# A change to a kernel

A Trainium2 kernel in Tile. Each change is traced through the code before it is run; then its result is given, and at the end why.

## The inputs

From the reference program:

~~~python
kernel_name = 'mk_conv_attn_hybrid_d2_conv_nchw256_1e4387'
~~~

The reference program's inputs, by name, type and shape:

~~~text
x: float32 [4, 256, 64, 64]
L0_conv_w_off: float32 [27, 256, 3, 3]
L0_conv_b_off: float32 [27]
L0_conv_w_conv: float32 [256, 256, 3, 3]
L1_attn_gamma: float32 [256]
L1_attn_beta: float32 [256]
L1_attn_Wq: float32 [256, 256]
L1_attn_Wk: float32 [256, 256]
L1_attn_Wv: float32 [256, 256]
L1_attn_Wg: float32 [256, 256]
L1_attn_bg: float32 [256]
L1_attn_Wo: float32 [256, 256]
L1_attn_bo: float32 [256]
L1_ffn_router_w: float32 [8, 256]
L1_ffn_w1: float32 [8, 256, 256]
L1_ffn_b1: float32 [8, 256]
L1_ffn_w2: float32 [8, 256, 256]
L1_ffn_b2: float32 [8, 256]
~~~

## The kernel

This version passes the check below. Parts that the changes do not touch are left out, as marked.

~~~python
import math
from contextlib import ExitStack
import concourse.bass as bass
import concourse.tile as tile
from concourse import mybir
from concourse.masks import make_identity
from concourse._compat import with_exitstack
F32 = mybir.dt.float32
I32 = mybir.dt.int32
AF = mybir.ActivationFunctionType
ALU = mybir.AluOpType
AX = mybir.AxisListType
PSUM = bass.MemoryType.PSUM
DRAM = bass.MemoryType.DRAM
P = 128
B, C, H, W = 4, 256, 64, 64
HW = H * W
NCH = C // P
K2 = 9
NR = HW // P
# ... lines 21 to 24 left out
NE = 8
BLK = 512
NT = BLK // P
RB = BLK // W
STEPS = NR * K2
NGB = 8
AHEAD = NGB + 1
LOAD_AHEAD = 6
FIRST = 32
PERIOD = 22
# ... lines 35 to 44 stand in the diff
def conv_attn_moe_kernel(
    ctx: ExitStack,
    tc: tile.TileContext,
    x: bass.AP,
    w_off: bass.AP,
    b_off: bass.AP,
    w_conv: bass.AP,
    gamma: bass.AP,
    beta: bass.AP,
    wq: bass.AP,
    wk: bass.AP,
    wv: bass.AP,
    wg: bass.AP,
    bg: bass.AP,
    wo: bass.AP,
    bo: bass.AP,
    router_w: bass.AP,
    w1: bass.AP,
    b1: bass.AP,
    w2: bass.AP,
    b2: bass.AP,
    out: bass.AP,
):
    nc = tc.nc
    V, S, T, G = nc.vector, nc.scalar, nc.tensor, nc.gpsimd
    const = ctx.enter_context(tc.tile_pool(name="const", bufs=1))
    dram = ctx.enter_context(tc.tile_pool(name="dram", bufs=1, space=DRAM))
    ident = const.tile([P, P], F32, name="ident")
# ... lines 73 to 75 left out
    def block_diagonal(pool, name, size, value):
# ... lines 77 to 79 left out
        G.affine_select(
            out=mv, in_=mv, compare_op=ALU.is_ge, fill=0.0, base=0,
            pattern=[[-size, P // size], [0, size]], channel_multiplier=1,
        )
        G.affine_select(
            out=mv, in_=mv, compare_op=ALU.is_ge, fill=0.0, base=size - 1,
            pattern=[[size, P // size], [0, size]], channel_multiplier=-1,
# ... lines 87 to 90 left out
        with nc.allow_non_contiguous_dma(reason="a small vector, one element per partition"):
# ... lines 92 to 96 left out
    def load_weight(pool, ap, name):
        t = pool.tile([P, NCH, ap.shape[1]], F32, name=name)
        nc.sync.dma_start(t, ap.rearrange("(ch p) o -> p ch o", p=P))
        return t
    issued = []
    def in_turn(ins, others):
        for other in others:
            tc.add_manual_dep(
                ins.ins, other.ins.name,
                mybir.DependencyInfo(mybir.DependencyClass.NoSync, mybir.DependencyReason.DATA),
                reason="order of issue",
            )
# ... lines 109 to 117 left out
    def layernorm(pool, dst, src, name, twice=False):
# ... lines 119 to 130 left out
    t1 = [
        [dram.tile([BLK, C], F32, name=f"t1_{b}_{j}") for j in range(NBLK)]
        for b in range(B)
    ]
    with ExitStack() as actx:
# ... lines 136 to 143 left out
        ps_tp = actx.enter_context(tc.tile_pool(name="ps_tp", bufs=4, space=PSUM))
        ps_om = actx.enter_context(tc.tile_pool(name="ps_om", bufs=2, space=PSUM))
# ... lines 146 to 161 left out
        for ch in range(NCH):
# ... lines 163 to 201 left out
        def pieces(b):
# ... lines 203 to 216 left out
            def group_of(src):
                pm.append(ps_om.tile([P, NCH], F32, name=f"pm{b}_{len(pm)}", tag="om"))
# ... lines 219 to 224 left out
            def shift():
                V.scalar_tensor_tensor(nb, gm, -1.0, rs, ALU.mult, ALU.mult)
# ... lines 227 to 243 left out
            def block(q):
# ... lines 245 to 247 left out
                def norm(ch):
# ... lines 249 to 256 left out
                    S.activation(
                        t["xs"][:, ch, lo - y0 : hi - y0], xrv[:, ch, lo:hi], AF.Identity,
                        bias=nb[:, ch : ch + 1], scale=rs[:, ch : ch + 1],
                    )
                def turn(i):
                    xc = t["xs"][:, :, 1 : RB + 1].rearrange("p ch y x -> p ch (y x)")
                    t["tp"] = ps_tp.tile([P, C], F32, name=f"tpx{b}_{q}_{i}", tag="tp")
# ... lines 264 to 294 left out
                def shifted(kj):
                    ps = slice(kj * QUAD, (kj + 1) * QUAD)
                    to = slice(max(0, 1 - kj), W - max(0, kj - 1))
# ... lines 298 to 312 left out
                at = n + q * PERIOD
# ... lines 314 to 337 left out
            def placed():
                V.tensor_tensor(
                    tmp("pos", "pos"),
                    om[:, :, : 2 * K2].rearrange("p r (k two) -> p two r k", two=2),
                    grid, ALU.add,
                )
# ... lines 344 to 411 left out
        def turned(n):
            s = ss.pop(n)
            tps[n] = ps_tp.tile([P, C], F32, name=f"tps{n}", tag="tp")
            for ch in range(NCH):
                T.transpose(
                    tps[n][:, ch * P : (ch + 1) * P], s[:, ch * P : (ch + 1) * P], ident
                )
# ... lines 419 to 447 left out
        order = {nc.vector.engine, nc.scalar.engine, nc.tensor.engine, nc.gpsimd.engine}
        with tc.manual_schedule(engines=order):
# ... lines 450 to 456 left out
            for n in range(total + 2):
                b, at = divmod(n + LOAD_AHEAD, STEPS)
# ... lines 459 to 479 left out
    state = [
        [state_pool.tile([P, BLK * C // P], F32, name=f"st{b}_{j}") for j in range(NBLK)]
        for b in range(B)
# ... lines 483 to 485 left out
    def token_major(b, j):
        return state[b][j].rearrange("p (t c) -> p t c", c=C)
    def transpose_in(psum_pool, src, name):
        for ch in range(NCH):
            tp = psum_pool.tile([P, BLK], F32, name=f"{name}_{ch}", tag="tp")
            for i in range(NT):
                T.transpose(
                    tp[:, i * P : (i + 1) * P], src[:, i, ch * P : (ch + 1) * P], ident
                )
            yield ch, tp
    att_pool = ctx.enter_context(tc.tile_pool(name="att", bufs=1))
    att = att_pool.tile([P, NCH, B, B], F32, name="att")
    def project(psum_pool, w, src, ch, name):
        ps = psum_pool.tile([P, BLK], F32, name=name, tag="mm")
        for ci in range(NCH):
            T.matmul(
                ps, w[:, ci, ch * P : (ch + 1) * P], src[:, ci, :],
# ... lines 503 to 508 stand in the diff
        bs = bctx.enter_context(tc.tile_pool(name="b_s", bufs=2))
        bqk = bctx.enter_context(tc.tile_pool(name="b_qk", bufs=2 * B + 3))
        ps_tp = bctx.enter_context(tc.tile_pool(name="ps_tpb", bufs=3, space=PSUM))
        ps_mm = bctx.enter_context(tc.tile_pool(name="ps_mmb", bufs=4, space=PSUM))
# ... lines 513 to 518 stand in the diff
            for b in range(B):
                t = bt.tile([P, NT, C], F32, name=f"bt{b}_{j}", tag="t")
                nc.sync.dma_start(t, t1[b][j].rearrange("(t p) c -> p t c", p=P))
                layernorm(bs, t, t, f"l1_{b}_{j}", twice=True)
                mn = channel_major(b, j)
                for ch, tp in transpose_in(ps_tp, t, f"tpb{b}_{j}"):
                    S.activation(
                        mn[:, ch, :], tp, AF.Identity,
                        scale=gamma_c[:, ch : ch + 1], bias=beta_c[:, ch : ch + 1],
                    )
                q = bqk.tile([P, NCH, BLK], F32, name=f"q{b}_{j}", tag="qk")
                k = bqk.tile([P, NCH, BLK], F32, name=f"k{b}_{j}", tag="qk")
                for w, dst, n in ((wq_sb, q, "q"), (wk_sb, k, "k")):
                    for ch in range(NCH):
                        S.copy(dst[:, ch, :], project(ps_mm, w, mn, ch, f"p{n}{b}_{j}_{ch}"))
                qs.append(q)
                ks.append(k)
            for s_ in range(B):
                for t_ in range(B):
                    for ch in range(NCH):
                        junk = bs.tile([P, BLK], F32, name=f"junk{s_}{t_}{ch}_{j}", tag="junk")
                        V.scalar_tensor_tensor(
                            junk, qs[s_][:, ch, :], 1.0, ks[t_][:, ch, :],
                            ALU.mult, ALU.mult,
                            accum_out=parts[:, ch, s_ * B + t_, j : j + 1],
                        )
        per_ch = bw.tile([P, NCH, B * B], F32, name="per_ch")
        V.tensor_reduce(per_ch, parts, AX.X, ALU.add)
        pl = ps_mm.tile([P, NCH * B * B], F32, name="pl", tag="mm")
        T.matmul(pl, head_sum, per_ch.rearrange("p ch n -> p (ch n)"), start=True, stop=True)
        rows = NCH * B
        lg = bw.tile([P, rows, B], F32, name="lg")
        V.tensor_scalar(lg, pl.rearrange("p (r t) -> p r t", t=B), ATT_SCALE, None, ALU.mult)
        mx = bw.tile([P, rows], F32, name="mx")
        V.tensor_reduce(mx, lg, AX.X, ALU.max)
        V.tensor_tensor(
            lg, lg, mx.unsqueeze(2).to_broadcast([P, rows, B]), ALU.subtract
        )
        S.activation(lg, lg, AF.Exp)
        V.tensor_reduce(mx, lg, AX.X, ALU.add)
        V.reciprocal(mx, mx)
        V.tensor_tensor(
# ... lines 561 to 568 stand in the diff
    G.iota(rank_i, pattern=[[-1, NE]], base=NE, channel_multiplier=0)
    rank = route_pool.tile([P, NE], F32, name="rank")
    V.tensor_copy(rank, rank_i)
    base0_i = route_pool.tile([P, NE], I32, name="base0_i")
    G.iota(base0_i, pattern=[[CAP, NE]], base=0, channel_multiplier=0)
    base0 = route_pool.tile([P, NE], F32, name="base0")
# ... lines 575 to 588 stand in the diff
    place_i = route_pool.tile([P, NT], I32, name="place_i")
    G.iota(place_i, pattern=[[1, NT]], base=0, channel_multiplier=NT)
# ... lines 591 to 596 stand in the diff
        return ap.unsqueeze(1).to_broadcast([P, NG, NE])
    def first_max(pool, lg, name, which):
        m = pool.tile([P, NG], F32, name=f"m{which}_{name}", tag=f"top_m{which}")
        V.tensor_reduce(m, lg, AX.X, ALU.max)
        oh = pool.tile([P, NG, NE], F32, name=f"oh{which}_{name}", tag=f"top_oh{which}", bufs=1)
        V.tensor_tensor(oh, lg, over_experts(m), ALU.is_equal)
        V.tensor_tensor(oh, oh, over_tiles(rank), ALU.mult)
        mr = pool.tile([P, NG], F32, name=f"mr{which}_{name}", tag=f"top_mr{which}")
# ... lines 605 to 626 stand in the diff
                    os_[j, s_] = bt.tile(
                        [P, NCH, BLK], F32, name=f"mix{s_}_{j}", tag="o", bufs=B
                    )
            for ch in range(NCH):
                pv = project(ps_mm, wv_sb, channel_major(t_, j), ch, f"pv{t_}_{j}_{ch}")
                for s_ in range(B):
                    o, a = os_[j, s_][:, ch, :], att[:, ch, s_, t_ : t_ + 1]
                    if t_ == 0:
                        S.activation(o, pv, AF.Copy, scale=a)
                    else:
                        V.scalar_tensor_tensor(o, pv, a, o, ALU.mult, ALU.add)
        def gate(j, b):
            g = gs[j, b] = bt.tile([P, NCH, BLK], F32, name=f"gate{b}_{j}", tag="g")
            for ch in range(NCH):
                S.activation(
                    g[:, ch, :],
                    project(ps_mm, wg_sb, channel_major(b, j), ch, f"pg{b}_{j}_{ch}"),
                    AF.Sigmoid, bias=bg_c[:, ch : ch + 1],
                )
# ... lines 646 to 652 stand in the diff
                )
                V.tensor_tensor(t, t, bo_sb.unsqueeze(1).to_broadcast([P, 2, C]), ALU.add)
        def gated(j, b):
            o, g = os_[j, b], gs.pop((j, b))
            for ch in range(NCH):
                V.tensor_tensor(o[:, ch, :], o[:, ch, :], g[:, ch, :], ALU.mult)
        def output(j, b):
            o = os_.pop((j, b))
            for i in range(0, NT, 2):
                po = ps_mm.tile([P, 2, C], F32, name=f"po{b}_{j}_{i}", tag="mm")
                pos_[j, b, i] = po
                for n in range(2):
                    for ch in range(NCH):
                        T.matmul(
# ... lines 667 to 669 left out
        def added(j, b):
            t2 = token_major(b, j)
            for i in range(0, NT, 2):
                V.tensor_tensor(
                    t2[:, i : i + 2, :], pos_.pop((j, b, i)), ts.pop((j, b, i)), ALU.add
                )
        def stats(j, b):
            t2 = token_major(b, j)
            st = bs.tile([P, NT, V.BN_STATS_DIM], F32, name=f"l3st{b}_{j}", tag="ln_st")
            mv = bs.tile([P, NT, V.BN_AGGR_DIM], F32, name=f"l3mv{b}_{j}", tag="ln_mv")
            for i in range(NT):
                V.bn_stats(st[:, i, :], t2[:, i, :])
                V.bn_aggr(mv[:, i, :], st[:, i, :])
            r = rstd_of(bs, mv[:, :, 1], NT, f"l3_{b}_{j}")
            in_turn(issued[-1], scattered)
            scattered.clear()
            lns[j, b] = r, mv
        def shift(j, b):
            r, mv = lns[j, b]
            nb = bs.tile([P, NT], F32, name=f"l3nb{b}_{j}", tag="ln_nb")
            V.scalar_tensor_tensor(nb, mv[:, :, 0], -1.0, r, ALU.mult, ALU.mult)
# ... lines 691 to 697 stand in the diff
            r, nb = lns.pop((j, b))
            for i in range(NT):
                S.activation(
                    u[:, i, :C], t2[:, i, :], AF.Identity,
# ... lines 702 to 708 stand in the diff
            uT = uTs.pop((j, b))
            pr = ps_s.tile([NE, BLK], F32, name=f"pr{b}_{j}", tag="small")
            for ch in range(NCH):
                T.matmul(
                    pr, rw_sb[:, ch, :], uT[:, ch, :], start=(ch == 0), stop=(ch == NCH - 1),
                )
            lTs[j, b] = bs.tile([NE, BLK], F32, name=f"lT{b}_{j}", tag="lT", bufs=1)
            S.copy(lTs[j, b], pr)
        def logits_back(j, b):
            lT = lTs.pop((j, b))
            if b == 0:
                pls[j] = ps_s.tile([P, NG, NE], F32, name=f"pl{j}", tag="pl")
            for i in range(NT):
                T.transpose(
                    pls[j][:, b * NT + i, :], lT[:, i * P : (i + 1) * P], ident[:NE, :NE]
                )
        picked = {}
        def pick(j):
            lg = bs.tile([P, NG, NE], F32, name=f"lg{j}", tag="lg", bufs=1)
            V.tensor_copy(lg, pls.pop(j))
            m1, oh1, mr1 = first_max(bs, lg, f"{j}", 1)
            V.scalar_tensor_tensor(lg, oh1, -3.0e38, lg, ALU.mult, ALU.add)
            m2, oh2, _ = first_max(bs, lg, f"{j}", 2)
            dl = bs.tile([P, NG], F32, name=f"dl{j}", tag="dl")
            V.tensor_tensor(dl, m1, m2, ALU.subtract)
            S.activation(gates[:, j, 0], dl, AF.Sigmoid)
            S.activation(gates[:, j, 1], dl, AF.Sigmoid, scale=-1.0)
            for b in range(B):
                S.copy(us[j, b][:, :, C + 1], mr1[:, b * NT : (b + 1) * NT])
            c = bs.tile([P, NE, NG], F32, name=f"c{j}", tag="c", bufs=1)
            V.tensor_tensor(c.rearrange("p e n -> p n e"), oh1, oh2, ALU.add)
            upto = bs.tile([P, NE, NG], F32, name=f"upto{j}", tag="upto", bufs=1)
            V.tensor_tensor_scan(
                upto.rearrange("p e n -> p (e n)"),
                same_expert.rearrange("p e n -> p (e n)"),
                c.rearrange("p e n -> p (e n)"), 0.0, ALU.mult, ALU.add,
            )
            picked[j] = c, upto, oh1, oh2
        def count(j):
            c, upto, oh1, oh2 = picked[j]
            pp = ps_s.tile([P, NE * NG + NE], F32, name=f"pp{j}", tag="small")
            of_tiles = pp[:, : NE * NG]
            T.matmul(of_tiles, ones, upto.rearrange("p e n -> p (e n)"), start=True, stop=False)
            T.matmul(
                of_tiles, not_earlier, c.rearrange("p e n -> p (e n)"), start=False, stop=True
            )
            T.matmul(pp[:, NE * NG :], ones, upto[:, :, NG - 1], start=True, stop=True)
            picked[j] = pp, oh1, oh2
        waiting = []
# ... lines 758 to 764 stand in the diff
                ALU.add,
            )
            after = bs.tile([P, NE], F32, name=f"base{j}", tag="base")
            V.tensor_tensor(after, pp[:, NE * NG :], base, ALU.add)
            bases[j] = after
            slots = bs.tile([P, 2, NG], I32, name=f"slots{j}", tag="slots")
            for k, oh in enumerate((oh1, oh2)):
                V.tensor_tensor(oh, oh, pos, ALU.mult)
# ... lines 773 to 784 stand in the diff
                in_turn(s, issued[-1:])
                scattered.append(s)
                tc.declare_no_dep(s.ins, group="scatter", reason="disjoint rows")
                tc.add_to_no_dep_group("scatter", s.ins)
        def block(j):
            now, last = j < NBLK, j > 0
            if last:
                turned(j - 1, 2)
            if now:
                value(j, 0)
                residual(j, 0)
            if last:
                logits(j - 1, 2)
                shift(j - 1, 3)
                normed(j - 1, 3)
            if now:
                residual(j, 1)
                value(j, 1)
            if last:
                turned(j - 1, 3)
                logits_back(j - 1, 2)
            if now:
                value(j, 2)
            if last:
                logits(j - 1, 3)
            if now:
                gate(j, 0)
            if last:
                logits_back(j - 1, 3)
# ... lines 814 to 818 left out
                output(j, 0)
            if last:
                pick(j - 1)
            if now:
                gate(j, 2)
            if last:
                count(j - 1)
            if now:
                added(j, 0)
                stats(j, 0)
                gated(j, 2)
                output(j, 1)
            if last:
                placed(j - 1)
            if now:
                scatter(4)
                shift(j, 0)
                normed(j, 0)
                gate(j, 3)
                added(j, 1)
                stats(j, 1)
                scatter(4)
                output(j, 2)
                residual(j, 2)
                gated(j, 3)
                shift(j, 1)
                turned(j, 0)
                logits(j, 0)
                normed(j, 1)
                output(j, 3)
                added(j, 2)
                stats(j, 2)
                scatter(8)
                turned(j, 1)
                logits_back(j, 0)
                residual(j, 3)
                logits(j, 1)
                added(j, 3)
                shift(j, 2)
                normed(j, 2)
# ... lines 859 to 1034 stand in the diff
    from concourse.bass_utils import run_bass_kernel_spmd
    a = {n: np.asarray(v) for n, v in inputs.items()}
    laid = {
        "x": a["x"],
        "w_off": a["L0_conv_w_off"].transpose(1, 2, 3, 0).reshape(C, K2, NOFF),
        "b_off": a["L0_conv_b_off"],
        "w_conv": a["L0_conv_w_conv"].transpose(1, 2, 3, 0).reshape(C, K2, C),
        "gamma": a["L1_attn_gamma"],
        "beta": a["L1_attn_beta"],
        "wq": a["L1_attn_Wq"],
# ... lines 1045 to 1050 left out
        "router_w": a["L1_ffn_router_w"].T,
        "w1": a["L1_ffn_w1"],
        "b1": a["L1_ffn_b1"].T,
        "w2": a["L1_ffn_w2"],
# ... lines 1055 to 1058 left out
    for name, v in laid.items():
        v = np.ascontiguousarray(v)
        arrays[f"in_{name}"] = v
        args.append(
            nc.dram_tensor(f"in_{name}", v.shape, mybir.dt.from_np(v.dtype), kind="ExternalInput").ap()
        )
    args.append(nc.dram_tensor("out_0", (B, C, H, W), F32, kind="ExternalOutput").ap())
# ... lines 1066 to 1069 left out
~~~

## The check

Each version is built for the chip and then run in the instruction-level simulator with its race detector on. The run must end, and the outputs must be finite and agree with the reference within bounds. A version can fail by a data race, a semaphore race, a deadlock, NaN or inf, wrong values, a read of memory that it has not written, or a refusal by the build. The simulator fills memory that was never written with NaN and refuses most reads of bytes that still belong to an earlier tile. Tile gives a tile its slot at its first write; tiles of one tag take their slots in the order in which the code first writes them, while other ready work may be reordered; a deadlock over slots is found when the kernel is built. The race detector takes semaphore waits and drains, with what follows from them, as order. Queue order serves between TensorE's matmuls and transposes, except in the row-tile case below; on another engine it does not order a compute instruction's write after an earlier compute instruction's read, whatever the distance. It also counts as data races, when nothing orders them, two engines on one PSUM bank and 32-partition quadrant, reads included; two matmuls from different row tiles of one tiling mode into one bank and quadrant; and two Pool instructions in which different Q7 cores both read or both write the same 16 partitions, the cores being counted from each operand's start partition. A wait on an engine's compute instruction covers its earlier compute instructions. Most reads of SBUF or PSUM bytes last written under another tensor's name are refused, padding included.

## Change 1, to the kernel above

~~~diff
--- before.py
+++ after.py
@@ -35,10 +35,15 @@
 NBLK = HW // BLK
 GROUP = 8
 EPS = 1e-5
-TOK = B * HW
-CAP = TOK + BLK
-NTILE = (2 * TOK + NE * (BLK - 1)) // BLK
+HALVES = 2
+HB = NBLK // HALVES
+TOK = B * HB * BLK
+TB = 256
+NTB = TB // P
+CAP = TOK + TB
+NTILE = (2 * TOK + NE * (TB - 1)) // TB
 NG = B * NT
+WROW = 4 * C + 2 + C
 ROW = C + 4
 ATT_SCALE = 1.0 / math.sqrt(DHEAD) / math.sqrt(HW)
 @with_exitstack
@@ -503,6 +508,7 @@
                 start=(ci == 0), stop=(ci == NCH - 1),
             )
         return ps
+    experts = dram.tile([NE, P, WROW], F32, name="experts")
     with ExitStack() as bctx:
         bw = bctx.enter_context(tc.tile_pool(name="b_w", bufs=1))
         bt = bctx.enter_context(tc.tile_pool(name="b_t", bufs=3))
@@ -513,6 +519,20 @@
         wq_sb = load_weight(bw, wq, "wq_sb")
         wk_sb = load_weight(bw, wk, "wk_sb")
         head_sum = block_diagonal(bw, "head_sum", DHEAD, 1.0)
+        for e in range(NE):
+            for n, w in enumerate((w1, w2)):
+                nc.sync.dma_start(
+                    experts[e, :, n * 2 * C : (n + 1) * 2 * C].rearrange(
+                        "p (ch o) -> p ch o", ch=NCH
+                    ),
+                    w[e].rearrange("(ch p) o -> p ch o", p=P),
+                )
+            with nc.allow_non_contiguous_dma(reason="a small vector, one element per partition"):
+                nc.sync.dma_start(
+                    experts[e, :, 4 * C : 4 * C + 2],
+                    b1.rearrange("(ch p) e -> p ch e", p=P)[:, :, e],
+                )
+            nc.sync.dma_start(experts[e, :, 4 * C + 2 :], b2[e].partition_broadcast(P))
         parts = bw.tile([P, NCH, B * B, NBLK], F32, name="parts")
         for j in range(NBLK):
             qs, ks = [], []
@@ -561,8 +581,8 @@
             att.rearrange("p ch s t -> p (ch s) t"), lg,
             mx.unsqueeze(2).to_broadcast([P, rows, B]), ALU.mult,
         )
-    xs_rows = dram.tile([NE * CAP + BLK, ROW], F32, name="xs_rows")
-    ys_rows = dram.tile([2 * TOK, C], F32, name="ys_rows")
+    xs_rows = [dram.tile([NE * CAP + TB, ROW], F32, name=f"xs_rows{g}") for g in range(HALVES)]
+    ys_rows = [dram.tile([2 * TOK, C], F32, name=f"ys_rows{g}") for g in range(HALVES)]
     route_pool = ctx.enter_context(tc.tile_pool(name="route", bufs=1))
     gates = route_pool.tile([P, NBLK, 2, NG], F32, name="gates")
     rank_i = route_pool.tile([P, NE], I32, name="rank_i")
@@ -575,14 +595,12 @@
     V.tensor_copy(base0, base0_i)
     ones = route_pool.tile([P, P], F32, name="ones")
     G.memset(ones, 1.0)
-    earlier = route_pool.tile([P, P], F32, name="earlier")
-    G.memset(earlier, 1.0)
+    not_earlier = route_pool.tile([P, P], F32, name="not_earlier")
+    G.memset(not_earlier, -1.0)
     G.affine_select(
-        out=earlier, in_=earlier, compare_op=ALU.is_gt, fill=0.0, base=0,
-        pattern=[[1, P]], channel_multiplier=-1,
+        out=not_earlier, in_=not_earlier, compare_op=ALU.is_ge, fill=0.0, base=0,
+        pattern=[[-1, P]], channel_multiplier=1,
     )
-    not_earlier = route_pool.tile([P, P], F32, name="not_earlier")
-    V.tensor_tensor(not_earlier, earlier, ones, ALU.subtract)
     same_expert = route_pool.tile([P, NE, NG], F32, name="same_expert")
     G.memset(same_expert, 1.0)
     G.memset(same_expert[:, :, 0:1], 0.0)
@@ -591,6 +609,9 @@
     place = route_pool.tile([P, NT, ROW - C], F32, name="place")
     G.memset(place, 0.0)
     V.tensor_copy(place[:, :, 0], place_i)
+    no_row = route_pool.tile([P, ROW], F32, name="no_row")
+    G.memset(no_row, 0.0)
+    G.memset(no_row[:, C : C + 1], float(TOK))
     def over_experts(ap):
         return ap.unsqueeze(2).to_broadcast([P, NG, NE])
     def over_tiles(ap):
@@ -605,22 +626,21 @@
         V.tensor_reduce(mr, oh, AX.X, ALU.max)
         V.tensor_tensor(oh, oh, over_experts(mr), ALU.is_equal)
         return m, oh, mr
+    bu = ctx.enter_context(tc.tile_pool(name="d_u", bufs=B + 2))
+    bs = ctx.enter_context(tc.tile_pool(name="d_s", bufs=2))
+    ps_mm = ctx.enter_context(tc.tile_pool(name="ps_mmd", bufs=4, space=PSUM))
+    ps_tp = ctx.enter_context(tc.tile_pool(name="ps_tpd", bufs=2, space=PSUM))
+    ps_s = ctx.enter_context(tc.tile_pool(name="ps_sd", bufs=1, space=PSUM))
+    rw_sb = load_weight(route_pool, router_w, "rw_sb")
     with ExitStack() as bctx:
         bw = bctx.enter_context(tc.tile_pool(name="d_w", bufs=1))
         bt = bctx.enter_context(tc.tile_pool(name="d_t", bufs=2))
-        bu = bctx.enter_context(tc.tile_pool(name="d_u", bufs=B + 2))
-        bs = bctx.enter_context(tc.tile_pool(name="d_s", bufs=2))
-        ps_mm = bctx.enter_context(tc.tile_pool(name="ps_mmd", bufs=4, space=PSUM))
-        ps_tp = bctx.enter_context(tc.tile_pool(name="ps_tpd", bufs=2, space=PSUM))
-        ps_s = bctx.enter_context(tc.tile_pool(name="ps_sd", bufs=1, space=PSUM))
         wv_sb = load_weight(bw, wv, "wv_sb")
         wg_sb = load_weight(bw, wg, "wg_sb")
         wo_sb = load_weight(bw, wo, "wo_sb")
-        rw_sb = load_weight(bw, router_w, "rw_sb")
         bo_sb = bw.tile([P, C], F32, name="bo_sb")
         nc.sync.dma_start(bo_sb, bo.partition_broadcast(P))
         ts, gs, os_, pos_, lns, us, uTs, lTs, pls, bases = {}, {}, {}, {}, {}, {}, {}, {}, {}, {}
-        bases[-1] = base0
         def value(j, t_):
             if t_ == 0:
                 for s_ in range(B):
@@ -646,7 +666,7 @@
         def residual(j, b):
             for i in range(0, NT, 2):
                 t = ts[j, b, i] = bt.tile(
-                    [P, 2, C], F32, name=f"dt{b}_{j}_{i}", tag="t", bufs=4
+                    [P, 2, C], F32, name=f"dt{b}_{j}_{i}", tag="t", bufs=3
                 )
                 nc.sync.dma_start(
                     t, t1[b][j][i * P : (i + 2) * P].rearrange("(t p) c -> p t c", p=P)
@@ -691,7 +711,7 @@
             lns[j, b] = r, nb
             u = us[j, b] = bu.tile([P, NT, ROW], F32, name=f"u{b}_{j}", tag="u")
             V.tensor_scalar(
-                u[:, :, C:], place, float((b * NBLK + j) * BLK), None, ALU.add
+                u[:, :, C:], place, float((b * HB + j % HB) * BLK), None, ALU.add
             )
         def normed(j, b):
             t2, u = token_major(b, j), us[j, b]
@@ -702,7 +722,7 @@
                     bias=nb[:, i : i + 1], scale=r[:, i : i + 1],
                 )
         def turned(j, b):
-            uT = uTs[j, b] = bt.tile([P, NCH, BLK], F32, name=f"uT{b}_{j}", tag="uT", bufs=1)
+            uT = uTs[j, b] = bs.tile([P, NCH, BLK], F32, name=f"uT{b}_{j}", tag="uT", bufs=1)
             for ch, tp in transpose_in(ps_tp, us[j, b], f"tpu{b}_{j}"):
                 S.copy(uT[:, ch, :], tp)
         def logits(j, b):
@@ -758,7 +778,7 @@
         scattered = []
         def placed(j):
             pp, oh1, oh2 = picked.pop(j)
-            base = bases[j - 1]
+            base = bases[j - 1] if j % HB else base0
             pos = bs.tile([P, NG, NE], F32, name=f"pos{j}", tag="lg", bufs=1)
             V.tensor_tensor(
                 pos, pp[:, : NE * NG].rearrange("p (e n) -> p n e", n=NG), over_tiles(base),
@@ -773,12 +793,15 @@
                 row = bs.tile([P, NG], F32, name=f"row{j}_{k}", tag="row")
                 V.tensor_reduce(row, oh, AX.X, ALU.add)
                 V.tensor_copy(slots[:, k], row)
-            waiting.extend((us[j, n // NT], slots, n, k) for n in range(NG) for k in range(2))
+            waiting.extend(
+                (us[j, n // NT], slots, n, k, xs_rows[j // HB])
+                for n in range(NG) for k in range(2)
+            )
         def scatter(most):
             for _ in range(min(most, len(waiting))):
-                u, slots, n, k = waiting.pop(0)
+                u, slots, n, k, rows_ = waiting.pop(0)
                 s = G.indirect_dma_start(
-                    out=xs_rows,
+                    out=rows_,
                     out_offset=bass.IndirectOffsetOnAxis(ap=slots[:, k, n : n + 1], axis=0),
                     in_=u[:, n % NT, :], in_offset=None,
                 )
@@ -859,176 +882,234 @@
                 stats(j, 3)
                 logits_back(j, 1)
             scatter(len(waiting))
+        plans = {}
+        def plan(g):
+            base = bases[(g + 1) * HB - 1]
+            ends = route_pool.tile([P, NE], I32, name=f"ends{g}")
+            V.tensor_copy(ends, base)
+            nt = route_pool.tile([P, NE], I32, name=f"nt{g}")
+            V.tensor_tensor(base, base, base0, ALU.subtract)
+            V.tensor_scalar(base, base, float(TB - 1), None, ALU.add)
+            V.tensor_copy(nt, base)
+            V.tensor_single_scalar(nt, nt, TB.bit_length() - 1, ALU.arith_shift_right)
+            ntf = route_pool.tile([P, NE], F32, name=f"ntf{g}")
+            V.tensor_copy(ntf, nt)
+            yield
+            cum = route_pool.tile([P, NE], F32, name=f"cum{g}")
+            V.tensor_copy(cum[:, 0:1], ntf[:, 0:1])
+            for e in range(1, NE):
+                V.tensor_tensor(
+                    cum[:, e : e + 1], cum[:, e - 1 : e], ntf[:, e : e + 1], ALU.add
+                )
+            yield
+            past = bs.tile([P, NCH, BLK], F32, name=f"past{g}", tag="uT", bufs=1)
+            past = past.rearrange("p ch n -> p (ch n)")[:, : NTILE * NE].rearrange(
+                "p (q e) -> p q e", e=NE
+            )
+            V.tensor_tensor(
+                past, tile_f.unsqueeze(2).to_broadcast([P, NTILE, NE]),
+                cum.unsqueeze(1).to_broadcast([P, NTILE, NE]), ALU.is_ge,
+            )
+            ef = bs.tile([P, NTILE], F32, name=f"ef{g}", tag="ef", bufs=1)
+            V.tensor_reduce(ef, past, AX.X, ALU.add)
+            yield
+            V.tensor_tensor(
+                past, past, ntf.unsqueeze(1).to_broadcast([P, NTILE, NE]), ALU.mult
+            )
+            off = bs.tile([P, NTILE], F32, name=f"off{g}", tag="off", bufs=1)
+            V.tensor_reduce(off, past, AX.X, ALU.add)
+            yield
+            V.tensor_tensor(off, tile_f, off, ALU.subtract)
+            V.tensor_scalar(off, off, float(TB), None, ALU.mult)
+            V.scalar_tensor_tensor(off, ef, float(CAP), off, ALU.mult, ALU.add)
+            V.tensor_scalar(off, off, float(NE * CAP), None, ALU.min)
+            V.tensor_scalar(ef, ef, float(NE - 1), None, ALU.min)
+            tile_row = route_pool.tile([P, NTILE], I32, name=f"tile_row{g}")
+            V.tensor_copy(tile_row, off)
+            yield
+            tile_e = route_pool.tile([P, NTILE], I32, name=f"tile_e{g}")
+            V.tensor_copy(tile_e, ef)
+            tile_rank = route_pool.tile([P, NTILE], F32, name=f"tile_rank{g}")
+            V.tensor_scalar(tile_rank, ef, -1.0, float(NE), ALU.mult, ALU.add)
+            plans[g] = ends, tile_row, tile_e, tile_rank
+        def fill(g):
+            for e in range(-1, NE):
+                end = NE * CAP
+                if e >= 0:
+                    end = nc.sync.value_load(
+                        plans[g][0][0:1, e : e + 1], min_val=e * CAP, max_val=e * CAP + TOK
+                    )
+                s = nc.sync.dma_start(
+                    xs_rows[g][bass.ds(end, TB)].rearrange("(p t) c -> p t c", p=P),
+                    no_row.unsqueeze(1).to_broadcast([P, NTB, ROW]),
+                )
+                tc.declare_no_dep(s.ins, group="scatter", reason="disjoint rows")
+                tc.add_to_no_dep_group("scatter", s.ins)
+        tile_i = route_pool.tile([P, NTILE], I32, name="tile_i")
+        G.iota(tile_i, pattern=[[1, NTILE]], base=0, channel_multiplier=0)
+        tile_f = route_pool.tile([P, NTILE], F32, name="tile_f")
+        V.tensor_copy(tile_f, tile_i)
         order = {nc.vector.engine, nc.scalar.engine, nc.tensor.engine}
-        with tc.manual_schedule(engines=order):
-            for j in range(NBLK + 1):
-                block(j)
-        base = bases[NBLK - 1]
-        ends = route_pool.tile([P, NE], I32, name="ends")
-        V.tensor_copy(ends, base)
-        V.tensor_tensor(base, base, base0, ALU.subtract)
-        nt = route_pool.tile([P, NE], I32, name="nt")
-        V.tensor_scalar(base, base, float(BLK - 1), None, ALU.add)
-        V.tensor_copy(nt, base)
-        V.tensor_single_scalar(nt, nt, BLK.bit_length() - 1, ALU.arith_shift_right)
-    plan = ctx.enter_context(tc.tile_pool(name="plan", bufs=1))
-    no_rows = plan.tile([P, NT, ROW], F32, name="no_rows")
-    G.memset(no_rows, 0.0)
-    V.tensor_scalar(no_rows[:, :, C], place_i, float(TOK), None, ALU.add)
-    ntf = plan.tile([P, NE], F32, name="ntf")
-    V.tensor_copy(ntf, nt)
-    cum = plan.tile([P, NE], F32, name="cum")
-    V.tensor_copy(cum[:, 0:1], ntf[:, 0:1])
-    for e in range(1, NE):
-        V.tensor_tensor(
-            cum[:, e : e + 1], cum[:, e - 1 : e], ntf[:, e : e + 1], ALU.add
-        )
-    tile_i = plan.tile([P, NTILE], I32, name="tile_i")
-    G.iota(tile_i, pattern=[[1, NTILE]], base=0, channel_multiplier=0)
-    tile_f = plan.tile([P, NTILE], F32, name="tile_f")
-    V.tensor_copy(tile_f, tile_i)
-    past = plan.tile([P, NTILE, NE], F32, name="past")
-    V.tensor_tensor(
-        past, tile_f.unsqueeze(2).to_broadcast([P, NTILE, NE]),
-        cum.unsqueeze(1).to_broadcast([P, NTILE, NE]), ALU.is_ge,
-    )
-    ef = plan.tile([P, NTILE], F32, name="ef")
-    V.tensor_reduce(ef, past, AX.X, ALU.add)
-    V.tensor_tensor(
-        past, past, ntf.unsqueeze(1).to_broadcast([P, NTILE, NE]), ALU.mult
-    )
-    off = plan.tile([P, NTILE], F32, name="off")
-    V.tensor_reduce(off, past, AX.X, ALU.add)
-    V.tensor_tensor(off, tile_f, off, ALU.subtract)
-    V.tensor_scalar(off, off, float(BLK), None, ALU.mult)
-    V.scalar_tensor_tensor(off, ef, float(CAP), off, ALU.mult, ALU.add)
-    V.tensor_scalar(off, off, float(NE * CAP), None, ALU.min)
-    V.tensor_scalar(ef, ef, float(NE - 1), None, ALU.min)
-    tile_row = plan.tile([P, NTILE], I32, name="tile_row")
-    V.tensor_copy(tile_row, off)
-    tile_e = plan.tile([P, NTILE], I32, name="tile_e")
-    V.tensor_copy(tile_e, ef)
-    tile_rank = plan.tile([P, NTILE], F32, name="tile_rank")
-    V.tensor_scalar(tile_rank, ef, -1.0, float(NE), ALU.mult, ALU.add)
-    mw = ctx.enter_context(tc.tile_pool(name="m_w", bufs=3))
-    mt = ctx.enter_context(tc.tile_pool(name="m_t", bufs=3))
-    ps_tp = ctx.enter_context(tc.tile_pool(name="ps_tpm", bufs=3, space=PSUM))
-    ps_h = ctx.enter_context(tc.tile_pool(name="ps_hm", bufs=2, space=PSUM))
-    ps_y = ctx.enter_context(tc.tile_pool(name="ps_ym", bufs=3, space=PSUM))
-    def fetch(q):
+        ctx.enter_context(tc.manual_schedule(engines=order))
+        for j in range(NBLK):
+            block(j)
+            if j == HB:
+                for _ in plan(0):
+                    pass
+                fill(0)
+    mctx = ctx.enter_context(ExitStack())
+    mw = mctx.enter_context(tc.tile_pool(name="m_w", bufs=3))
+    mt = mctx.enter_context(tc.tile_pool(name="m_t", bufs=3))
+    fetched, xTs, places = {}, {}, {}
+    def fetch(g, q):
+        _, tile_row, tile_e, _ = plans[g]
         e = nc.sync.value_load(tile_e[0:1, q : q + 1], min_val=0, max_val=NE - 1)
         row = nc.sync.value_load(tile_row[0:1, q : q + 1], min_val=0, max_val=NE * CAP)
-        xt = mt.tile([P, NT, ROW], F32, name=f"xt{q}", tag="xt", bufs=4)
+        xt = mt.tile([P, NTB, ROW], F32, name=f"xt{g}_{q}", tag="xt")
         nc.sync.dma_start(
-            xt, xs_rows[bass.ds(row, BLK)].rearrange("(p t) c -> p t c", p=P)
+            xt, xs_rows[g][bass.ds(row, TB)].rearrange("(p t) c -> p t c", p=P)
         )
-        w1_sb = mw.tile([P, NCH, C], F32, name=f"w1_{q}", tag="w1")
-        w2_sb = mw.tile([P, NCH, C], F32, name=f"w2_{q}", tag="w2")
-        for w, dst in ((w1, w1_sb), (w2, w2_sb)):
-            nc.sync.dma_start(
-                dst, w[bass.ds(e, 1)].rearrange("e (ch p) o -> p (e ch) o", p=P)
-            )
-        b1_sb = mw.tile([P, NCH, 1], F32, name=f"b1_{q}", tag="b1")
-        with nc.allow_non_contiguous_dma(reason="a small vector, one element per partition"):
-            nc.sync.dma_start(
-                b1_sb, b1.rearrange("(ch p) e -> p ch e", p=P)[:, :, bass.ds(e, 1)]
-            )
-        b2_sb = mw.tile([P, C], F32, name=f"b2_{q}", tag="b2")
-        nc.sync.dma_start(b2_sb, b2[bass.ds(e, 1)].to_broadcast([P, C]))
-        return xt, w1_sb, w2_sb, b1_sb, b2_sb
-    xTs, places = {}, {}
-    def turned_in(q):
-        xt = fetched[q][0]
-        xT = xTs[q] = mt.tile([P, NCH, BLK], F32, name=f"xT{q}", tag="xT", bufs=2)
-        for ch, tp in transpose_in(ps_tp, xt, f"tpx{q}"):
-            V.tensor_copy(xT[:, ch, :], tp)
-        second = mt.tile([P, NT], F32, name=f"second{q}", tag="second")
+        w = mw.tile([P, WROW], F32, name=f"w{g}_{q}", tag="w")
+        nc.sync.dma_start(w, experts[bass.ds(e, 1)].rearrange("e p w -> p (e w)"))
+        fetched[g, q] = xt, w
+    def turned_in(g, q):
+        xt = fetched[g, q][0]
+        tp = ps_tp.tile([P, NCH, TB], F32, name=f"tpx{g}_{q}", tag="tp")
+        for ch in range(NCH):
+            for i in range(NTB):
+                T.transpose(
+                    tp[:, ch, i * P : (i + 1) * P], xt[:, i, ch * P : (ch + 1) * P], ident
+                )
+        xTs[g, q] = mt.tile([P, NCH, TB], F32, name=f"xT{g}_{q}", tag="xT", bufs=2)
+        S.copy(xTs[g, q], tp)
+        second = mt.tile([P, NTB], F32, name=f"second{g}_{q}", tag="second")
         V.tensor_scalar(
-            second, xt[:, :, C + 1], tile_rank[:, q : q + 1], float(TOK),
+            second, xt[:, :, C + 1], plans[g][3][:, q : q + 1], float(TOK),
             ALU.not_equal, ALU.mult,
         )
-        to = places[q] = mt.tile([P, NT], I32, name=f"to{q}", tag="to", bufs=8)
+        to = places[g, q] = mt.tile([P, NTB], I32, name=f"to{g}_{q}", tag="to", bufs=8)
         V.tensor_tensor(to, second, xt[:, :, C], ALU.add)
-    def expert(q):
-        xt, w1_sb, w2_sb, b1_sb, b2_sb = fetched[q]
-        xT = xTs.pop(q)
-        hT = mt.tile([P, NCH, BLK], F32, name=f"hT{q}", tag="hT", bufs=2)
+    def expert(g, q, following):
+        xt, w = fetched.pop((g, q))
+        w1_sb = w[:, : 2 * C].rearrange("p (ch o) -> p ch o", ch=NCH)
+        w2_sb = w[:, 2 * C : 4 * C].rearrange("p (ch o) -> p ch o", ch=NCH)
+        b2_sb = w[:, 4 * C + 2 :]
+        xT = xTs.pop((g, q))
+        hT = mt.tile([P, NCH, TB], F32, name=f"hT{g}_{q}", tag="hT", bufs=2)
         for f in range(NCH):
-            ph = ps_h.tile([P, BLK], F32, name=f"ph{q}_{f}", tag="h")
+            ph = ps_mm.tile([P, TB], F32, name=f"ph{g}_{q}_{f}", tag="mm")
             for ch in range(NCH):
                 T.matmul(
                     ph, w1_sb[:, ch, f * P : (f + 1) * P], xT[:, ch, :],
                     start=(ch == 0), stop=(ch == NCH - 1),
                 )
-            S.activation(hT[:, f, :], ph, AF.Gelu, bias=b1_sb[:, f])
-        if q + 1 < NTILE:
-            turned_in(q + 1)
-        y = mt.tile([P, NT, C], F32, name=f"y{q}", tag="y", bufs=4)
-        for i in range(0, NT, 2):
-            py = ps_y.tile([P, 2, C], F32, name=f"py{q}_{i}", tag="y")
-            for n in range(2):
-                for f in range(NCH):
-                    T.matmul(
-                        py[:, n, :], hT[:, f, (i + n) * P : (i + n + 1) * P],
-                        w2_sb[:, f, :], start=(f == 0), stop=(f == NCH - 1),
-                    )
-            V.tensor_tensor(
-                y[:, i : i + 2, :], py, b2_sb.unsqueeze(1).to_broadcast([P, 2, C]), ALU.add
-            )
-            V.tensor_tensor(
-                y[:, i : i + 2, :], y[:, i : i + 2, :], xt[:, i : i + 2, :C], ALU.add
-            )
-        to = places.pop(q)
-        for i in range(NT):
+            S.activation(hT[:, f, :], ph, AF.Gelu, bias=w[:, 4 * C + f : 4 * C + f + 1])
+        if following:
+            turned_in(*following)
+        py = ps_mm.tile([P, NTB, C], F32, name=f"py{g}_{q}", tag="mm")
+        for n in range(NTB):
+            for f in range(NCH):
+                T.matmul(
+                    py[:, n, :], hT[:, f, n * P : (n + 1) * P],
+                    w2_sb[:, f, :], start=(f == 0), stop=(f == NCH - 1),
+                )
+        y = mt.tile([P, NTB, C], F32, name=f"y{g}_{q}", tag="y", bufs=4)
+        V.tensor_tensor(y, py, b2_sb.unsqueeze(1).to_broadcast([P, NTB, C]), ALU.add)
+        V.tensor_tensor(y, y, xt[:, :, :C], ALU.add)
+        to = places.pop((g, q))
+        for i in range(NTB):
             s = G.indirect_dma_start(
-                out=ys_rows,
+                out=ys_rows[g],
                 out_offset=bass.IndirectOffsetOnAxis(ap=to[:, i : i + 1], axis=0),
                 in_=y[:, i, :], in_offset=None,
                 bounds_check=2 * TOK - 1, oob_is_err=False,
             )
+            in_turn(s, scattered)
             tc.declare_no_dep(s.ins, group="results", reason="disjoint rows")
             tc.add_to_no_dep_group("results", s.ins)
-    for e in range(NE + 1):
-        end = NE * CAP
-        if e < NE:
-            end = nc.sync.value_load(
-                ends[0:1, e : e + 1], min_val=e * CAP, max_val=e * CAP + TOK
-            )
-        s = nc.sync.dma_start(
-            xs_rows[bass.ds(end, BLK)].rearrange("(p t) c -> p t c", p=P), no_rows
+        scattered.clear()
+        issued.append(s)
+    def results(g, n):
+        j, b = divmod(n, B)
+        yv = ys_rows[g].rearrange("(k b j p t) c -> k b j p t c", k=2, b=B, j=HB, p=P)
+        for k in range(2):
+            yk = bu.tile([P, NT, ROW], F32, name=f"yk{g}_{n}_{k}", tag="u")
+            yks[g, n, k] = yk.rearrange("p t c -> p (t c)")[:, : NT * C].rearrange(
+                "p (t c) -> p t c", c=C
+            )
+            nc.sync.dma_start(yks[g, n, k], yv[k, b, j])
+    def weighed(g, n, k):
+        j, b = divmod(n, B)
+        r, yk = token_major(b, g * HB + j), yks.pop((g, n, k))
+        for i in range(NT):
+            m = b * NT + i
+            V.scalar_tensor_tensor(
+                r[:, i, :], yk[:, i, :], gates[:, g * HB + j, k, m : m + 1], r[:, i, :],
+                ALU.mult, ALU.add,
+            )
+    def leaving(g, n):
+        j, b = divmod(n, B)
+        oT = bu.tile([P, NT, ROW], F32, name=f"oT{g}_{n}", tag="u")
+        oT = oT.rearrange("p t c -> p (t c)")[:, : NCH * BLK].rearrange(
+            "p (ch n) -> p ch n", ch=NCH
         )
-        tc.declare_no_dep(s.ins, group="scatter", reason="disjoint rows")
-        tc.add_to_no_dep_group("scatter", s.ins)
-    order = {nc.vector.engine, nc.scalar.engine, nc.tensor.engine, nc.sync.engine}
-    with tc.manual_schedule(engines=order):
-        fetched = [fetch(q) for q in range(2)]
-        turned_in(0)
-        for q in range(NTILE):
-            if q + 2 < NTILE:
-                fetched.append(fetch(q + 2))
-            expert(q)
-    yv = ys_rows.rearrange("(k b j p t) c -> k b j p t c", k=2, b=B, j=NBLK, p=P)
-    for j in range(NBLK):
-        for b in range(B):
-            r = token_major(b, j)
-            for k in range(2):
-                yk = mt.tile([P, NT, C], F32, name=f"yk{b}_{j}_{k}", tag="y", bufs=4)
-                nc.sync.dma_start(yk, yv[k, b, j])
-                for i in range(NT):
-                    n = b * NT + i
-                    V.scalar_tensor_tensor(
-                        r[:, i, :], yk[:, i, :], gates[:, j, k, n : n + 1], r[:, i, :],
-                        ALU.mult, ALU.add,
-                    )
-            oT = mt.tile([P, NCH, BLK], F32, name=f"oT{b}_{j}", tag="hT", bufs=2)
-            for ch, tp in transpose_in(ps_tp, r, f"tpo{b}_{j}"):
-                S.copy(oT[:, ch, :], tp)
-            nc.sync.dma_start(
-                out[b].rearrange("(ch p) h w -> p ch (h w)", p=P)[
-                    :, :, j * BLK : (j + 1) * BLK
-                ],
-                oT,
-            )
+        for ch, tp in transpose_in(ps_tp, token_major(b, g * HB + j), f"tpo{g}_{n}"):
+            S.copy(oT[:, ch, :], tp)
+        oTs[g, n] = oT
+    def stored(g, n):
+        j, b = divmod(n, B)
+        first = (g * HB + j) * BLK
+        nc.sync.dma_start(
+            out[b].rearrange("(ch p) h w -> p ch (h w)", p=P)[:, :, first : first + BLK],
+            oTs.pop((g, n)),
+        )
+    yks, oTs = {}, {}
+    tiles = [(g, q) for g in range(HALVES) for q in range(NTILE)]
+    last = NBLK - 1
+    between = {
+        0: lambda: turned(last, 2),
+        1: lambda: (shift(last, 3), normed(last, 3), logits(last, 2)),
+        2: lambda: (logits_back(last, 2), turned(last, 3)),
+        3: lambda: logits(last, 3),
+        4: lambda: logits_back(last, 3),
+        5: lambda: pick(last),
+        7: lambda: count(last),
+        8: lambda: placed(last),
+    }
+    planning = []
+    for n in range(12, 18):
+        between[n] = lambda n=n: (planning or planning.append(plan(1)), next(planning[0], None))
+    between[48] = lambda: fill(1)
+    AFTER = NTILE + 5
+    for n in range(HB * B):
+        at = AFTER + 4 * n
+        for when, fn in (
+            (at, lambda n=n: results(0, n)),
+            (at + 2, lambda n=n: weighed(0, n, 0)),
+            (at + 3, lambda n=n: weighed(0, n, 1)),
+            (at + 4, lambda n=n: leaving(0, n)),
+            (at + 5, lambda n=n: stored(0, n)),
+        ):
+            before = between.get(when)
+            between[when] = (lambda a=before, f=fn: (a(), f())) if before else fn
+    with tc.manual_schedule(engines={nc.sync.engine}):
+        fetch(*tiles[0])
+        fetch(*tiles[1])
+        turned_in(*tiles[0])
+        for n, (g, q) in enumerate(tiles):
+            if n + 2 < len(tiles):
+                fetch(*tiles[n + 2])
+            expert(g, q, tiles[n + 1] if n + 1 < len(tiles) else None)
+            between.pop(n, lambda: None)()
+            scatter(2)
+        for n in sorted(between):
+            between[n]()
+        for n in range(HB * B):
+            results(1, n)
+            weighed(1, n, 0)
+            weighed(1, n, 1)
+            leaving(1, n)
+            stored(1, n)
 def kernel(**inputs):
     import numpy as np
     import concourse.bacc as bacc
~~~

### Trace

1. Hunks in order.
- Constants: HB=4, TOK=8192, TB=256, NTB=2, CAP=8448, NTILE=(16384+2040)//256=71, WROW=1282, ROW=260.
- `experts` DRAM tile, filled by four DRAM-to-DRAM DMAs per expert.
- `xs_rows`, `ys_rows` become two tiles each.
- `not_earlier` built by one `affine_select`; `no_row` added.
- `bu`, `bs`, `ps_mm`, `ps_tp`, `ps_s`, `rw_sb` now live to the end.
- Tag "t" drops to 3 slots; "uT" moves to `bs`; token ids are per half; `base` restarts at j%4==0; scatters go to `xs_rows[j//HB]`.
- `plan(g)` generator, `fill(g)`, `block(j)` for j=0..7 only. The tail of block 7, `plan(1)`, `fill(1)` and the results of half 0 are interleaved through `between`.

2. PSUM. `ps_mm` 4 + `ps_tp` 2 + `ps_s` tags "small" and "pl" 1 each = 8 banks; the three MoE pools are gone. `tp` [P,2,256] and `py` [P,2,256] are 2048 B, `ph` 1024 B. In `py`, group n=0 ends before n=1 starts with `start=True`, so only bits of a finished group are cleared. Eight banks fit.

3. `experts`. Columns 0:512 w1, 512:1024 w2, 1024:1026 b1, 1026:1282 b2: all 1282 written under that name before `fetch` reads. The b1 transfer is 256 single elements, inside `allow_non_contiguous_dma`. The bias `w[:, 1024+f]` is a [P,1] SBUF operand, legal for ScalarE.

4. `not_earlier`. Old: `earlier` keeps 1 where i−p>0, minus ones gives −1 where i≤p. New: keeps −1 where p−i≥0. Same matrix. Both Pool instructions start at partition 0, so each core keeps its 16 partitions. `no_row` likewise: zeros, column C = 8192.

5. Tag "t" with 3 slots. Each `residual` writes two tiles; `added` frees two. Order in `block(j)`: `residual(j, 0)` takes slots one and two, `residual(j, 1)` takes slot three for i=0, and its i=2 tile is the fourth live tile. It needs the release of `ts[j,0,0]`, last read in `added(j, 0)`. With 4 slots this fitted exactly. Does the fourth tile close a cycle? The printed line is
`V.tensor_tensor(t, t, bo_sb..., ALU.add)`
and its indentation puts it inside the `for i` loop of `residual`, directly after the DMA. So VectorE holds, in program order: add on `dt1_0_0`, add on `dt1_0_2`, then `value(j, 1)`, ..., then `added(j, 0)`.

6. Following that for j=0. VectorE is in `order`, and `tc.manual_schedule(engines=order)` is entered through `ctx` before the block loop. The DMA into `dt1_0_2` is its first write and needs a slot: the three are held by `dt0_0_0`, `dt0_0_2`, `dt1_0_0`. Releases come from `added(0,0)` for the first two and `added(0,1)` for the third, all VectorE instructions traced after the add on `dt1_0_2`. That add waits on the DMA. The Trainium skill, page "PSUM — Partial Sum Buffer", states that the VectorE queue is strict FIFO. If the manual schedule keeps VectorE in traced order, the chain is: add → DMA → slot → `added(0,0)` → queued behind add. What `manual_schedule` fixes is not printed; its argument `order` and the hand-interleaved `block` point to traced order on those three engines. Lines 814 to 818 are left out, but they come after `residual(j, 1)` and `added(j, 0)` is printed later still. The cycle closes in the first block.

7. Could the cycle be broken elsewhere? `added(0,0)` needs `output(0,0)`, which needs `os_[0,0]` complete after `value(0,1..3)`. Those are VectorE accumulations also behind the stalled add. Only a scheduler free to pass over the add escapes; then `value`, `gate`, `gated`, `output`, `added` need no "t" slot and the fourth tile gets one late. Under fixed order nothing frees a slot.

8. Tag "uT" shared with `past`. After `block(4)`, `uT1_4` has been read by `logits(4,1)`, so `past0` gets the single slot; its readers are in `plan(0)`, before `turned(4,2)`. 71×8=568 ≤ 1024 elements, all written by the `is_ge` before the reduce. `past1` comes after `logits(7,3)` at n=3.

9. `plan(0)` after `block(4)`: `bases[3]` was written by `placed(3)` inside that block; tag "base" has 2 slots. `placed(4)` reads `base0`, so the in-place edits of `bases[3]` disturb nothing. `scatter(len(waiting))` ends `block(4)` with all half-0 scatters traced before `fill(0)`.

10. `plan(1)` steps. Five `yield`s need six `next` calls; n=12..17 gives six, so `plans[1]` is set at 17. `planning or planning.append(...)` builds it once. First use: `fill(1)` at 48, `fetch(1,0)` at n=69.

11. Late scatters. `placed(7)` at n=8 queues 32; `scatter(2)` drains them over n=8..23, into `xs_rows[1]`. `fill(1)` writes rows from each end onward, at most e·8448+8192+256=(e+1)·8448, and the spare block at 67584; disjoint from the scattered rows. `fetch` is outside the "scatter" group and so depends on all writers. Tag "u", 6 slots: four `us[7,*]` are free by n=23; `results(0,0)` is at 76, after the last half-0 expert at 70. Steady state holds at most two pairs of `yk` and one `oT`.

12. Padding rows. Column C=8192, column C+1=0 never equals a rank 1..8, so `to`=16384 > `bounds_check` 16383 and the row is skipped. Real ids (b·4+j%4)·512+p·4+t match `yv`'s "(k b j p t)". Schedule: last `at`=76+60=136, `stored` at 141, the last index of 142 tiles.

13. MoE slots. "w" and "xt" have 3 slots with fetch two ahead: `fetch(n+2)` runs while n and n+1 are live, and n−1 was released by the previous `expert`. Exactly three, no cycle. SBUF total cannot be formed, as pool lines are left out.

14. Weighing. The routing arithmetic, PSUM and the MoE slots close. The one fault the printed lines show is step 6: four live "t" tiles on three slots, with the VectorE add on the fourth traced ahead of the `added` that frees one, under a schedule naming VectorE. It is met at j=0, while the kernel is built, before anything in the MoE part. The doubt is whether the manual schedule lets ready VectorE work pass the stalled add. The forecast is a deadlock over slots.

Verdict before the run: it deadlocks (chance of passing: 22 in 100).

### Result

The version deadlocked.

~~~text
DeadlockException: Deadlock detected!
Tile dt1_0_2_23109 (needed by I-23110, InstDMACopy from kernel.py::671) is waiting for a slot of tag 't' of pool 'd_t' (bufs=3); all of that tag's slots are held by dt0_0_0_23100, dt0_0_2_23103, dt1_0_0_23106.
Tile pg0_0_0_23141 (needed by I-23142, InstMatmult from kernel.py::506) is waiting for a slot of tag 'mm' of pool 'ps_mmd' (bufs=4); all of that tag's slots are held by pv1_0_0_23112, pv1_0_1_23119, pv2_0_0_23126, pv2_0_1_23133.
If the tiles on a line above must be live at the same time, raise bufs= for their tag or give some of them another tag.
  line 1147, in kernel: with tile.TileContext(nc) as tc:
~~~

## Trying a fix

Step 5 of the trace found it: `dt1_0_2` needs a fourth slot of tag 't' while `dt0_0_0`, `dt0_0_2` and `dt1_0_0` hold all three. The second line, `pg0_0_0` behind four `pv` tiles of 'mm', follows from the stalled VectorE. Moving `residual(j, 1)` behind `added(j, 0)` keeps `bufs=3`.

~~~diff
--- before.py
+++ after.py
@@ -822,5 +822,4 @@
                 normed(j - 1, 3)
             if now:
-                residual(j, 1)
                 value(j, 1)
             if last:
@@ -852,4 +851,5 @@
                 gated(j, 2)
                 output(j, 1)
+                residual(j, 1)
             if last:
                 placed(j - 1)
~~~

Each `residual` now starts after the previous `added` has read its two tiles, so at most two of three 't' slots are live: `residual(j, 2)` already follows `added(j, 1)`, and `residual(j, 3)` follows `added(j, 2)`. `ts[j, 1, i]` is still written before `added(j, 1)`. The SBUF total stays as it was. The risk is a second fault in the mixture part, its races or its slots, which the build never reached. Chance of passing: 76 in 100.

The patched version passed the check.

The run confirms that the first slot cycle is gone, that no second fault was hidden behind it, and that the mixture part passes the check; the patched version was not run on a chip. The patch cures the fault and keeps `bufs=3`. The count of live tiles given before the run is in code order: the engines in `order` do not include `nc.sync`, so a `residual` DMA may take the free third slot before the previous `added` has read its tiles. The patch puts the VectorE adds on batch 1's residual behind `added(j, 0)`. Restoring `bufs=4` is another place to mend, if SBUF has room, which left-out pool lines decide.

## Why change 1 failed

The rule, from the code and the deadlock report: under a fixed engine order, the tiles of a tag written before the first instruction that can release one may not outnumber its `bufs`, when work on the extra tile is queued ahead of that release on the same engine. The earlier kernel had the same call order, and its fourth slot protected it.

On a chip. The build stops while the instructions are being ordered, so no program exists and nothing reaches a chip.

The trace in hindsight. Steps 5 and 6 decided the case, and they hold. Step 6 rested on a guess about what `manual_schedule` fixes; the deadlock settles that doubt, repeated in step 14, since the `added` that would free a slot did not pass the stalled add. The "mm" stall was not named, but step 7 placed the `value` accumulations behind that add. Step 13 left the SBUF sum open on left-out lines. The patched version keeps the lines of steps 2 to 4 and 8 to 13, and they passed the check there.

To carry over. When a change lowers `bufs` of a tag inside a `manual_schedule` region, count the tiles of that tag written before the first instruction that releases one. If the count exceeds `bufs`, check whether an instruction on the extra tile is traced ahead of the releasing readers on the same engine.
